# A change to a kernel

A Trainium2 kernel in raw Bass. Each change is traced through the code before it is run; then its result is given, and at the end why.

## The inputs

From the reference program:

~~~python
kernel_name = 'mk_decoder_postln_d2_seqx_r8_a5d8b7'
~~~

The reference program's inputs, by name, type and shape:

~~~text
x: float32 [8, 128, 512]
ctx_4096: float32 [8, 128, 512]
L0_attn_w1: float32 [512, 512]
L0_attn_w2: float32 [512, 512]
L0_attn_b2: float32 [512]
L0_attn_sparse_mask: float32 [512, 512]
L0_ffn_base_W: float32 [512, 512]
L0_ffn_router_W: float32 [8, 512]
L0_ffn_lora_A: float32 [8, 512, 16]
L0_ffn_lora_B: float32 [8, 16, 512]
L1_attn_in_proj_w: float32 [18560, 512]
L1_attn_conv_w: float32 [10240, 1, 4]
L1_attn_conv_b: float32 [10240]
L1_attn_dt_bias: float32 [128]
L1_attn_A_log: float32 [128]
L1_attn_D: float32 [128]
L1_attn_norm_w: float32 [8192]
L1_attn_out_proj_w: float32 [512, 8192]
L1_xattn_Wq: float32 [512, 4096]
L1_xattn_Wk: float32 [512, 1024]
L1_xattn_Wv: float32 [512, 1024]
L1_xattn_Wo: float32 [4096, 512]
L1_xattn_q_norm_w: float32 [128]
L1_xattn_k_norm_w: float32 [128]
L1_ffn_gate: float32 [8, 16]
L1_ffn_kernel: float32 [512, 512]
L1_ffn_bias: float32 [512]
L1_ffn_lora_A: float32 [16, 32, 512]
L1_ffn_lora_B: float32 [16, 512, 32]
L1_ffn_lora_A_shared: float32 [32, 512]
L1_ffn_lora_B_shared: float32 [512, 32]
~~~

## The kernel

This version passes the check below. Parts that the changes do not touch are left out, as marked.

~~~python
from contextlib import ExitStack
import concourse.bass as bass
from concourse import mybir
F32 = mybir.dt.float32
F32R = mybir.dt.float32r
ALU = mybir.AluOpType
ACT = mybir.ActivationFunctionType
AX = mybir.AxisListType
P = 128
NB = 8
S = 128
T = NB * S
D = 512
KD = D // P
HALF = T // 2
# ... lines 16 to 19 left out
HM, PM, NM, GM, KM = 128, 64, 128, 8, 4
INTER = HM * PM
JT = INTER // GM // P
HG = HM // GM
# ... lines 24 to 32 left out
START = 64
LAST = 6
class Core:
    def __init__(self, nc, ctx):
# ... lines 37 to 45 left out
        self.rstd = sb("rstd", [P, NB, 1])
# ... lines 47 to 53 left out
    def begin_at_start(self, counters):
        for handle in counters.values():
            self.nc.sync.sem_inc(handle, START)
# ... lines 57 to 61 left out
class NormSems:
    def __init__(self, c, tag):
# ... lines 64 to 67 left out
        self.rstd = c.sem(tag + "_norm_rstd")
# ... lines 69 to 77 left out
def norm_rstd(c, pool, s, b):
    pool.wait_ge(s.moments, b + 1)
    pool.tensor_scalar(c.rstd[:, b, :], c.moments[:, b, 1:2], 1e-5, None, ALU.add).then_inc(s.vareps, 1)
    pool.wait_ge(s.vareps, b + 1)
    pool.tensor_tensor(c.rstd[:, b, :], c.rstd[:, b, :], c.mhalf[:, 0:1], ALU.pow).then_inc(s.rstd, 1)
def norm_apply(c, v, s, b):
    v.wait_ge(s.rstd, b + 1)
    v.tensor_scalar(c.X[:, b, :], c.X[:, b, :], c.moments[:, b, 0:1], c.rstd[:, b, :],
                    ALU.subtract, ALU.mult).then_inc(s.normed, 1)
# ... lines 87 to 91 left out
        last = pe.transpose(bank[:, k * P:(k + 1) * P], c.X[:, b, k * P:(k + 1) * P], c.ident[:])
# ... lines 93 to 97 left out
def turned_lo(c, v, s, b, bank):
    v.wait_ge(s.hi, b + 1)
    v.tensor_tensor(c.XL[:, :, b * S:(b + 1) * S], bank[:, :].rearrange("p (k t) -> p k t", k=KD),
                    c.XH[:, :, b * S:(b + 1) * S].bitcast(F32), ALU.subtract).then_inc(s.lo, 1)
# ... lines 102 to 107 left out
def stage_masked_dense(c, x, w1, w2t, mask, b2, identity):
    nc = c.nc
    with ExitStack() as st:
# ... lines 111 to 126 left out
        with nc.Block() as block:
# ... lines 128 to 133 left out
            def _(act):
# ... lines 135 to 137 left out
                act.dma_start(B2[:], b2.rearrange("(o s) -> o s", o=1).broadcast_to([P, D])).then_inc(w_in, 16)
# ... lines 139 to 157 left out
            def _(v):
# ... lines 159 to 161 left out
                for k in range(KD):
                    v.wait_ge(product, k + 1)
                    v.tensor_tensor(A[:, k, :], c.bank[k][:, :], MASK[:, k, :], ALU.mult).then_inc(masked, 1)
                    v.wait_ge(attn_hi, k + 1)
                    v.tensor_tensor(AL[:, k, :], A[:, k, :], AH[:, k, :].bitcast(F32),
                                    ALU.subtract).then_inc(attn_lo, 1)
# ... lines 168 to 239 left out
    last = np.zeros((n, n))
# ... lines 241 to 243 left out
def stage_autocorrelation(c, ctx_dram, dft, nxt):
    nc = c.nc
    with ExitStack() as st:
# ... lines 247 to 263 left out
        q = sems(c, "b_", "dft_in const qf_ready qf_copied kf_ready spectra corr_ready corr_copied max8 less8 "
                          "max9 ninth less9 negmax exp picked rsum weights wt_ready wt_copied uf_ready "
                          "uf_copied wf_ready products out_ready next_in next_hi next_lo")
# ... lines 267 to 271 left out
        with nc.Block() as block:
# ... lines 273 to 283 left out
            def _(pe):
# ... lines 285 to 303 left out
                for b in range(NB):
# ... lines 305 to 322 left out
                    last.then_inc(q["out_ready"], 1)
# ... lines 324 to 327 left out
            def _(act):
                def spectra(b):
# ... lines 330 to 334 left out
                    if b >= 2:
                        act.wait_ge(q["exp"], b - 1)
# ... lines 337 to 348 left out
                    last.then_inc(q["exp"], 1)
# ... lines 350 to 367 left out
            def _(pool):
                pool.memset(L9[:], NEG).then_inc(q["const"], 1)
                for b in range(NB):
                    norm_rstd(c, pool, s, b)
                    if b == 1:
                        pool.wait_ge(q["next_hi"], 1)
                        pool.tensor_tensor(nxt["AL"][:], nxt["A"][:], nxt["AH"][:].bitcast(F32),
                                           ALU.subtract).then_inc(q["next_lo"], 1)
                    if b in (2, 3, 4, 5):
                        pool.wait_ge(q["next_hi"], b)
                        pool.tensor_tensor(nxt["WL"][:, b - 2, :], nxt["W"][:, b - 2, :],
                                           nxt["WH"][:, b - 2, :].bitcast(F32), ALU.subtract)\
                            .then_inc(q["next_lo"], 1)
            @block.vector
            def _(v):
                def spectra(b):
# ... lines 384 to 388 left out
                    v.tensor_tensor(P1[:, x, :], QS[:, x, :], c.bank[1][:, :], ALU.mult).then_inc(q["spectra"], 1)
                    v.wait_ge(q["kf_ready"], 2 * b + 2)
                    v.tensor_tensor(P2[:, x, :], QS[:, x, :], c.bank[2][:, :], ALU.mult).then_inc(q["spectra"], 1)
                def pick(b):
# ... lines 393 to 399 left out
                    if b:
                        v.wait_ge(q["exp"], b)
                    v.tensor_scalar(NM[:], M8[:, :, 0], -1.0, None, ALU.mult).then_inc(q["negmax"], 1)
# ... lines 403 to 416 left out
                    v.wait_ge(q["exp"], b + 1)
                    if b >= 2:
                        v.wait_ge(q["wt_ready"], b - 1)
                    for j in range(4):
                        v.scalar_tensor_tensor(cols(W[:, x, :], j), cols(R2, j), TAKEN, cols(E, j), ALU.is_le,
                                               ALU.mult, accum_out=SUM[:, j:j + 1]).then_inc(q["picked"], 1)
# ... lines 423 to 426 left out
                    v.tensor_tensor(wv, wv, RS[:].rearrange("p (j o) -> p j o", o=1).broadcast_to([P, 4, P]),
                                    ALU.mult).then_inc(q["weights"], 1)
# ... lines 429 to 431 left out
                for b in range(NB):
# ... lines 433 to 436 left out
                    if b:
                        v.wait_ge(q["out_ready"], b)
                    for i, (t, w) in enumerate(((AV, 5), (BV, 6), (BV, 5), (AV, 6))):
                        v.tensor_tensor(PR[:, i, :], t[:], c.bank[w][:, :], ALU.mult).then_inc(q["products"], 1)
# ... lines 441 to 444 left out
                    v.wait_ge(q["out_ready"], b + 1)
# ... lines 446 to 459 left out
def stage_routed_lora(c, w):
    nc = c.nc
    WH, WL, AH, AL, B = w["WH"], w["WL"], w["AH"], w["AL"], w["B"]
    with ExitStack() as st:
# ... lines 464 to 470 left out
        q = sems(c, "c_", "const low_ready logits max max2 negmax exp less2 picked rsum scaled mid "
                          "mt_ready mt_copied out_ready")
        s = NormSems(c, "c")
        with nc.Block() as block:
            @block.tensor
            def _(pe):
# ... lines 477 to 485 left out
                for b in range(NB):
# ... lines 487 to 499 left out
                    pe.matmul(c.bank[2 + b % 2][:, :], MT[:, b % 2, :], B[:], start=False,
                              stop=True).then_inc(q["out_ready"], 1)
# ... lines 502 to 505 left out
            def _(act):
                def exp(b):
                    act.wait_ge(q["negmax"], b + 1)
                    act.activation(EX[:, b, :], L[:, b, 0:E0], ACT.Exp, bias=NM[:, b:b + 1]).then_inc(q["exp"], 1)
                exp(0)
                for b in range(NB):
                    if b + 1 < NB:
                        exp(b + 1)
                    act.wait_ge(q["mt_ready"], b + 1)
                    if b >= 2:
                        act.wait_ge(q["out_ready"], b - 1)
# ... lines 517 to 526 left out
            def _(v):
                def route(b):
# ... lines 529 to 534 left out
                    v.tensor_scalar(NM[:, b:b + 1], M[:, b, 0:1], -1.0, None, ALU.mult).then_inc(q["negmax"], 1)
# ... lines 536 to 540 left out
                    v.wait_ge(q["exp"], b + 1)
                    v.scalar_tensor_tensor(WD[:, b, :], LR[:, b, 0:E0], TAKEN, EX[:, b, :], ALU.is_le, ALU.mult,
# ... lines 543 to 546 left out
                    v.tensor_scalar(WD[:, b, :], WD[:, b, :], RS[:, b:b + 1], SCALING0, ALU.mult,
                                    ALU.mult).then_inc(q["scaled"], 1)
# ... lines 549 to 551 left out
                    v.tensor_tensor(MID[:, b % 2, :].rearrange("p (e r) -> p e r", e=E0),
                                    low[:, 0:E0 * R0].rearrange("p (e r) -> p e r", e=E0),
                                    WD[:, b, :].rearrange("p (e o) -> p e o", o=1).broadcast_to([P, E0, R0]),
                                    ALU.mult).then_inc(q["mid"], 1)
                v.wait_ge(q["const"], 1)
                route(0)
                for b in range(NB):
# ... lines 559 to 562 left out
                    v.wait_ge(q["out_ready"], b + 1)
# ... lines 564 to 570 left out
def stage_mixer_dt(c, m, w_dt, dt_bias, a_log, params, rows):
    nc = c.nc
    with ExitStack() as st:
# ... lines 574 to 579 left out
        q = sems(c, "d0_", "in_ const w_hi w_lo x_ready u abs exp one log inverse rest ratio dt a adt sums "
                           "stored turned copied")
        with nc.Block() as block:
# ... lines 583 to 592 left out
            def _(pe):
                pe.wait_ge(q["w_lo"], 1)
                for h in range(2):
                    for k in range(KD):
                        t = slice(h * HALF, (h + 1) * HALF)
# ... lines 598 to 609 left out
            def _(act):
# ... lines 611 to 616 left out
                act.activation(EX[:], N[:], ACT.Exp, scale=-1.0).then_inc(q["exp"], 1)
# ... lines 618 to 630 left out
            def _(v):
                v.wait_ge(q["w_hi"], 1)
                v.tensor_tensor(WL[:], W[:], WH[:].bitcast(F32), ALU.subtract).then_inc(q["w_lo"], 1)
                for h in range(2):
                    v.wait_ge(q["x_ready"], h + 1)
                    v.tensor_scalar(U[:, h * HALF:(h + 1) * HALF], c.bank[h][:, :], BIAS[:], None,
                                    ALU.add).then_inc(q["u"], 1)
                v.wait_ge(q["exp"], 1)
                v.tensor_scalar(N[:], EX[:], 1.0, None, ALU.add).then_inc(q["one"], 1)
                v.wait_ge(q["log"], 1)
                v.scalar_tensor_tensor(N[:], N[:], -1.0, EX[:], ALU.add, ALU.subtract).then_inc(q["rest"], 1)
                v.wait_ge(q["inverse"], 1)
                v.wait_ge(q["rest"], 1)
                v.tensor_tensor(Z[:], Z[:], N[:], ALU.mult).then_inc(q["ratio"], 1)
                v.wait_ge(q["ratio"], 1)
                v.tensor_tensor(LN[:], LN[:], Z[:], ALU.subtract).then_inc(q["ratio"], 1)
# ... lines 647 to 652 left out
                v.tensor_scalar(Z[:], EX[:], A[:], -1.0, ALU.mult, ALU.mult).then_inc(q["adt"], 1)
                v.wait_ge(q["adt"], 1)
                v.wait_ge(q["const"], 4)
                for b in range(NB):
                    v.tensor_tensor_scan(N[:, b * S:(b + 1) * S], ONES[:], Z[:, b * S:(b + 1) * S], 0.0,
                                         ALU.mult, ALU.add).then_inc(q["sums"], 1)
                for i, dst in enumerate((m["DTT"], m["ACT"])):
                    v.wait_ge(q["turned"], i + 1)
                    for h in range(2):
                        v.tensor_copy(dst[:, 4 * h:4 * h + 4, :].rearrange("p b h -> p (b h)"),
                                      c.bank[2 + 2 * i + h][:, :]).then_inc(q["copied"], 1)
def stage_mixer(c, m, w_groups, wo_groups, rows):
    nc = c.nc
    with ExitStack() as st:
        def sb(name, shape, dt=F32):
            return st.enter_context(nc.sbuf_tensor(name, shape, dt))
        WR = sb("d_w", [P, WSLOT, KD, P])
        WH, WL = sb("d_w_hi", [P, WSLOT, KD, P], F32R), sb("d_w_lo", [P, WSLOT, KD, P], F32R)
        HS, GATE = sb("d_hs", [P, 2, T]), sb("d_gate", [P, 2, T])
        BC, GM_ = sb("d_bc", [P, 2, T]), sb("d_cb", [P, T])
        R = sb("d_decay", [P, 2, 2, T])
        XDT = sb("d_xdt", [P, NB, P])
        SQ, SQS = sb("d_sq", [P, JT, S]), sb("d_sq_sum", [P, 2, S])
        GT = sb("d_gated", [P, JT, T])
        GH, GL = sb("d_gated_hi", [P, 2, 4, S], F32R), sb("d_gated_lo", [P, 2, 4, S], F32R)
        WOR = sb("d_wo", [P, 2, D])
        WOH, WOL = sb("d_wo_hi", [P, JT, D], F32R), sb("d_wo_lo", [P, JT, D], F32R)
        ACG, DTG = sb("d_acg", [P, NB, HG]), sb("d_dtg", [P, NB, HG])
        PC, PD, PN = sb("d_conv", [P, NCONV, KM + 1]), sb("d_d", [P, JT]), sb("d_nw", [P, JT])
        VAR, RV = sb("d_var", [P, NB]), sb("d_rstd", [P, NB])
        w_in = [c.sem(f"d_w_in{i}") for i in range(WSLOT)]
# ... lines 684 to 690 stand in the diff
        def conv_item(i):
            return i if i < 2 else 1 + i // 2
        def is_gate(i):
            return i >= 3 and i % 2 == 1
        def wait_w_used(eng, g, i):
            if i < 0:
                g, i = g - 1, i + LPG
            if is_gate(i):
                eng.wait_ge(q["gate_ready"], START + g * (2 * JT) + 2 * ((i - 3) // 2) + 2)
            else:
                eng.wait_ge(q["conv_ready"], START + g * (2 * NCONV) + 2 * conv_item(i) + 2)
        def proj_bank(i, h):
            return c.bank[(0, 6)[i % 2] + h]
        def tokens(h):
            return slice(h * HALF, (h + 1) * HALF)
        def heads(ap, b0, j):
            return ap[:, b0:b0 + 4, 2 * j:2 * j + 2].rearrange("p b (h o) -> p b h o", o=1)\
                .broadcast_to([P, 4, 2, PM])
        WO_AFTER = {2: (0, 1), 3: (2,), 4: (3,), 5: (4,), 6: (5,), 7: (6, 7)}
        with nc.Block() as block:
            @block.sync
            def _(sp):
                def weight(g, i):
                    sp.wait_ge(q["w_split"], START + g * LPG + i - WSLOT + 1)
                    sp.dma_start(WR[:, i % WSLOT, :, :], w_groups[bass.ds(g, 1), i, :, :]
                                 .rearrange("o p (k n) -> p (o k) n", k=KD)).then_inc(w_in[i % WSLOT], 16)
                def group(g):
                    weight(g, 0)
                    weight(g, 1)
                    for j in range(JT):
                        weight(g, 2 + 2 * j)
                        weight(g, 3 + 2 * j)
                        sp.wait_ge(q["y_ready"], START + 2 * (g * JT + j - 1))
                        sp.dma_start(R[:, j % 2, :, :].rearrange("p h t -> p (h t)"),
                                     rows[bass.ds(g, 1), j, :].broadcast_to([P, 2 * T])
# ... lines 726 to 734 left out
            def _(pe):
                def project(g, i):
                    pe.wait_ge(q["w_split"], START + g * LPG + i + 1)
                    w = i % WSLOT
                    if i == 5:
                        pe.wait_ge(q["acc"], START + g * NB)
                    for h in range(2):
                        p, pg = (i - 2, g) if i >= 2 else (LPG + i - 2, g - 1)
                        if is_gate(p):
                            pe.wait_ge(q["gate"], START + pg * (2 * JT) + (p - 3) + h + 1)
                        else:
                            pe.wait_ge(q["tap"], START + 3 * (pg * (2 * NCONV) + 2 * conv_item(p) + h + 1))
                        for k in range(KD):
                            last = three_pass(pe, proj_bank(i, h)[:, :], WH[:, w, k, :], WL[:, w, k, :],
                                              c.XH[:, k, tokens(h)], c.XL[:, k, tokens(h)],
                                              k == 0, k == KD - 1)
                        last.then_inc(q["gate_ready"] if is_gate(i) else q["conv_ready"], 1)
                def cb(g):
                    pe.wait_ge(q["silu"], START + g * (2 * NCONV) + 4)
                    pe.wait_ge(q["skip"], START + 2 * g * JT)
                    for h in range(2):
# ... lines 756 to 759 left out
                        last.then_inc(q["cb_ready"], 1)
                def turn_hs(g, j):
                    for h in range(2):
                        pe.wait_ge(q["silu"], START + g * (2 * NCONV) + 2 * (2 + j) + h + 1)
                        pe.wait_ge(q["xdt"], START + 2 * (g * JT + j - 1) + h + 1)
# ... lines 765 to 767 left out
                        last.then_inc(q["hs_turned"], 1)
                def scan(g, j):
                    if j == 0:
                        pe.wait_ge(q["var"], START + g * NB)
                    for h in range(2):
                        pe.wait_ge(q["scores"], START + 2 * (g * JT + j) + h + 1)
                        pe.wait_ge(q["xdt"], START + 2 * (g * JT + j) + h + 1)
                        pe.wait_ge(q["skip"], START + 2 * (g * JT + j - 1) + h + 1)
                        for b in range(4 * h, 4 * h + 4):
                            for e in range(2):
                                last = pe.matmul(c.bank[2 + h][e * PM:(e + 1) * PM, (b % 4) * S:(b % 4 + 1) * S],
                                                 XDT[:, b, e * PM:(e + 1) * PM],
                                                 R[:, j % 2, e, b * S:(b + 1) * S], start=True, stop=True)
                        last.then_inc(q["y_ready"], 1)
                def out(g, last_group):
                    pe.wait_ge(q["wo_split"], START + (g + 1) * JT)
                    pe.wait_ge(q["gate"], START + (g + 1) * (2 * JT) + (0 if last_group else 2))
                    for b in range(NB):
                        pe.wait_ge(q["acc"], START + g * NB + b - 1)
                        for j in range(JT):
                            if j % 4 == 0:
                                pe.wait_ge(q["g_lo"], START + 2 * (g * NB + b) + j // 4 + 1)
# ... lines 790 to 792 left out
                            if j % 4 == 3:
                                last.then_inc(q["out_ready"], 1)
                        if b == 0:
                            pe.wait_ge(q["skip"], START + 2 * (g + 1) * JT)
                            if not last_group:
                                pe.wait_ge(q["cb"], START + 2 * (g + 2))
                        pe.wait_ge(q["sq_sum"], START + g * NB + b + 1)
                        pe.wait_ge(q["var"], START + g * NB + b)
                        pe.matmul(c.bank[2][:, 2 * b:2 * b + 2], SQS[:, b % 2, :], m["ONE2"][:], start=True,
                                  stop=True).then_inc(q["ssq_ready"], 1)
                        if last_group and b >= 3:
                            turn(c, pe, s, b - 3, c.bank[4])
                def group(g, last_group=False):
# ... lines 806 to 813 left out
                    if not last_group:
# ... lines 815 to 817 left out
                        cb(g + 1)
# ... lines 819 to 823 left out
                cb(0)
# ... lines 825 to 832 left out
            def _(act):
# ... lines 834 to 838 left out
                def wo_hi(g, i):
                    act.wait_ge(q["wo_scaled"], START + g * JT + i + 1)
                    act.wait_ge(q["out_ready"], START + 2 * g * NB)
                    act.activation(WOH[:, i, :], WOR[:, i % 2, :], ACT.Copy).then_inc(q["wo_hi"], 1)
                def evac(g, i):
                    n = conv_item(i)
                    for h in range(2):
                        act.wait_ge(q["conv_ready"], START + g * (2 * NCONV) + 2 * n + h + 1)
                        if n == 0 and h == 0:
                            act.wait_ge(q["conv_par"], START + g + 1)
                        if i < 2:
                            act.wait_ge(q["cb_ready"], START + 2 * g)
                            dst = BC[:, i, tokens(h)]
                        else:
                            j = n - 2
                            act.wait_ge(q["skip"], START + 2 * (g * JT + j - 1))
                            dst = HS[:, j % 2, tokens(h)]
                        act.activation(dst, proj_bank(i, h)[:, :], ACT.Identity, bias=PC[:, n, KM:KM + 1],
                                       scale=PC[:, n, KM - 1:KM]).then_inc(q["evac"], 1)
                def silu(g, i):
                    n = conv_item(i)
                    for h in range(2):
                        act.wait_ge(q["tap"], START + 3 * (g * (2 * NCONV) + 2 * n + h + 1))
                        dst = BC[:, i, tokens(h)] if i < 2 else HS[:, (n - 2) % 2, tokens(h)]
                        act.activation(dst, dst, ACT.Silu).then_inc(q["silu"], 1)
                def gate(g, j):
                    for h in range(2):
                        act.wait_ge(q["gate_ready"], START + g * (2 * JT) + 2 * j + h + 1)
                        act.wait_ge(q["gated"], START + 2 * (g * JT + j - 1))
# ... lines 868 to 874 stand in the diff
                    if b == 0:
                        act.wait_ge(q["gated"], START + 2 * (g + 1) * JT)
                    for x in range(2):
                        act.wait_ge(q["out_ready"], START + 2 * (g * NB + b - 1) + x + 1)
                        act.activation(GH[:, x, :, :], GT[:, 4 * x:4 * x + 4, b * S:(b + 1) * S],
                                       ACT.Copy).then_inc(q["g_hi"], 1)
                def gated_sq(g, b):
                    act.wait_ge(q["sq_sum"], START + g * NB + b)
                    act.activation(SQ[:, :, :], GT[:, :, b * S:(b + 1) * S], ACT.Square).then_inc(q["g_sq"], 1)
                def group(g, last_group=False):
                    for j in range(JT - 1):
                        i = 4 + 2 * j
                        w_hi(g, i + 1)
                        evac(g, i)
                        if i + 2 < LPG:
                            w_hi(g, i + 2)
                        elif not last_group:
                            w_hi(g + 1, 0)
                        silu(g, i)
                        gate(g, j + 1)
                        for k in WO_AFTER.get(j + 1, ()):
                            wo_hi(g, k)
                        exp(g, j + 1)
                    if not last_group:
                        w_hi(g + 1, 1)
                        evac(g + 1, 0)
                        w_hi(g + 1, 2)
                        evac(g + 1, 1)
                        w_hi(g + 1, 3)
                        evac(g + 1, 2)
                    gated_hi(g, 0)
                    if not last_group:
                        silu(g + 1, 0)
                        silu(g + 1, 1)
                        silu(g + 1, 2)
                        w_hi(g + 1, 4)
                        gate(g + 1, 0)
                        exp(g + 1, 0)
# ... lines 913 to 920 left out
                evac(0, 0)
                w_hi(0, 3)
                silu(0, 0)
                evac(0, 1)
                w_hi(0, 4)
                silu(0, 1)
                evac(0, 2)
                silu(0, 2)
                gate(0, 0)
                exp(0, 0)
                with act.Fori(0, GM - 1) as g:
                    group(g)
                group(GM - 1, True)
                for b in range(NB - 4, NB):
                    turned_hi(c, act, s, b, c.bank[4])
            @block.gpsimd
            def _(pool):
                def w_lo(g, i):
                    w = i % WSLOT
                    pool.wait_ge(q["w_hi"], START + g * LPG + i + 1)
                    pool.tensor_tensor(WL[:, w, :, :], WR[:, w, :, :], WH[:, w, :, :].bitcast(F32),
                                       ALU.subtract).then_inc(q["w_split"], 1)
                def wo(g, i):
                    if i == 0:
                        pool.wait_ge(q["wo_split"], START + g * JT)
                        pool.tensor_copy(PN[:], m["PAR"][:, bass.ds(g, 1), NCONV * (KM + 1) + JT:]
                                         .rearrange("p o n -> p (o n)")).then_inc(q["nw"], 1)
                        pool.wait_ge(q["nw"], START + g + 1)
                    pool.wait_ge(wo_in[i % 2], 16 * (g * (JT // 2) + i // 2 + 1))
                    pool.tensor_tensor(WOR[:, i % 2, :], WOR[:, i % 2, :], PN[:, i:i + 1].broadcast_to([P, D]),
                                       ALU.mult).then_inc(q["wo_scaled"], 1)
                    pool.wait_ge(q["wo_hi"], START + g * JT + i + 1)
                    pool.tensor_tensor(WOL[:, i, :], WOR[:, i % 2, :], WOH[:, i, :].bitcast(F32),
                                       ALU.subtract).then_inc(q["wo_split"], 1)
                def diff(g, j):
                    pool.wait_ge(rows_in[j % 2], 16 * (g * (JT // 2) + j // 2 + 1))
                    if j == 0:
                        pool.wait_ge(q["tok_par"], START + 2 * g + 2)
                    for h in range(2):
                        r = R[:, j % 2, :, tokens(h)].rearrange("p e (b t) -> p e b t", b=4)
                        a = ACG[:, 4 * h:4 * h + 4, 2 * j:2 * j + 2].rearrange("p b (e o) -> p e b o", o=1)
                        pool.tensor_tensor(r, r, a.broadcast_to([P, 2, 4, S]), ALU.subtract).then_inc(q["diff"], 1)
                def gated_lo(g, b):
                    for x in range(2):
                        pool.wait_ge(q["g_hi"], START + 2 * (g * NB + b) + x + 1)
                        pool.tensor_tensor(GL[:, x, :, :], GT[:, 4 * x:4 * x + 4, b * S:(b + 1) * S],
                                           GH[:, x, :, :].bitcast(F32), ALU.subtract).then_inc(q["g_lo"], 1)
                def rstd(g, b):
                    pool.wait_ge(q["var"], START + g * NB + b + 1)
                    pool.tensor_tensor(RV[:, b:b + 1], VAR[:, b:b + 1], c.mhalf[:, 0:1], ALU.pow).then_inc(q["rstd"], 1)
                def group(g, last_group=False):
                    for j in range(JT - 1):
                        i = 4 + 2 * j
                        w_lo(g, i + 1)
                        diff(g, j + 1)
                        if i + 2 < LPG:
                            w_lo(g, i + 2)
                        elif not last_group:
                            w_lo(g + 1, 0)
                        for k in WO_AFTER.get(j + 1, ()):
                            wo(g, k)
                    if not last_group:
                        w_lo(g + 1, 1)
                        w_lo(g + 1, 2)
                        diff(g + 1, 0)
                        w_lo(g + 1, 3)
                    gated_lo(g, 0)
                    if not last_group:
                        w_lo(g + 1, 4)
                    for b in range(1, NB + 1):
                        if b < NB:
                            gated_lo(g, b)
                        rstd(g, b - 1)
# ... lines 994 to 997 left out
                diff(0, 0)
# ... lines 999 to 1004 left out
            def _(v):
                def tables(g):
                    v.wait_ge(q["evac"], START + g * (2 * NCONV))
                    v.wait_ge(q["tap"], START + 3 * g * (2 * NCONV))
                    v.wait_ge(q["diff"], START + 2 * g * JT)
                    v.wait_ge(q["xdt"], START + 2 * g * JT)
                    v.tensor_copy(PC[:].rearrange("p n k -> p (n k)"), m["PAR"][:, bass.ds(g, 1), 0:NCONV * (KM + 1)]
                                  .rearrange("p o n -> p (o n)")).then_inc(q["conv_par"], 1)
                    v.tensor_copy(ACG[:], m["ACT"][:, :, bass.ds(g * HG, HG)]).then_inc(q["tok_par"], 1)
                    v.tensor_copy(DTG[:], m["DTT"][:, :, bass.ds(g * HG, HG)]).then_inc(q["tok_par"], 1)
                    v.wait_ge(q["conv_par"], START + g + 1)
                    v.wait_ge(q["tok_par"], START + 2 * g + 2)
                def skip_table(g):
                    v.tensor_copy(PD[:], m["PAR"][:, bass.ds(g, 1), NCONV * (KM + 1):NCONV * (KM + 1) + JT]
                                  .rearrange("p o n -> p (o n)")).then_inc(q["d_par"], 1)
                def conv(g, i):
                    n = conv_item(i)
                    for h in range(2):
                        item = g * (2 * NCONV) + 2 * n + h
                        dst = BC[:, i, tokens(h)] if i < 2 else HS[:, (n - 2) % 2, tokens(h)]
                        dst = dst.rearrange("p (b t) -> p b t", b=4)
                        src = proj_bank(i, h)[:, :].rearrange("p (b t) -> p b t", b=4)
                        v.wait_ge(q["evac"], START + item + 1)
                        for back in range(1, KM):
                            if back > 1:
                                v.wait_ge(q["tap"], START + 3 * item + back - 1)
                            v.scalar_tensor_tensor(dst[:, :, back:], src[:, :, :S - back],
                                                   PC[:, n, KM - 1 - back:KM - back], dst[:, :, back:],
                                                   ALU.mult, ALU.add).then_inc(q["tap"], 1)
                def cb_mask(g):
                    for h in range(2):
                        v.wait_ge(q["cb_ready"], START + 2 * g + h + 1)
                        v.tensor_tensor(GM_[:, tokens(h)].rearrange("p (b t) -> p b t", b=4),
# ... lines 1038 to 1048 stand in the diff
                        v.wait_ge(q["y_ready"], START + 2 * (g * JT + j - 1) + h + 1)
                        v.tensor_tensor(XDT[:, 4 * h:4 * h + 4, :].rearrange("p b (e n) -> p b e n", e=2),
                                        c.bank[4 + h][:, :].rearrange("p (b e n) -> p b e n", b=4, e=2),
                                        heads(DTG, 4 * h, j), ALU.mult).then_inc(q["xdt"], 1)
                def scores(g, j):
                    if j == 0:
                        v.wait_ge(q["cb"], START + 2 * g + 2)
# ... lines 1056 to 1063 stand in the diff
                        v.wait_ge(q["g_lo"], START + 2 * g * NB)
                        v.wait_ge(q["g_sq"], START + g * NB)
                    for h in range(2):
                        n = 2 * (g * JT + j) + h
                        gt = GT[:, j, tokens(h)]
                        v.wait_ge(q["y_ready"], START + n + 1)
                        v.scalar_tensor_tensor(gt, HS[:, j % 2, tokens(h)], PD[:, j:j + 1], c.bank[2 + h][:, :],
                                               ALU.mult, ALU.add).then_inc(q["skip"], 1)
                        v.wait_ge(q["skip"], START + n + 1)
                        v.wait_ge(q["gate"], START + n + 1)
                        v.tensor_tensor(gt, gt, GATE[:, j % 2, tokens(h)], ALU.mult).then_inc(q["gated"], 1)
                def acc(g, last_group):
                    for b in range(NB + 1):
                        if b < NB:
                            v.wait_ge(q["g_sq"], START + g * NB + b + 1)
                            v.wait_ge(q["ssq_ready"], START + g * NB + b - 1)
                            v.tensor_reduce(SQS[:, b % 2, :], SQ[:].rearrange("p j t -> p t j"), AX.X, ALU.add)\
                             .then_inc(q["sq_sum"], 1)
                        if b:
                            v.wait_ge(q["rstd"], START + g * NB + b)
                            v.wait_ge(q["out_ready"], START + 2 * (g * NB + b))
                            v.scalar_tensor_tensor(c.X[:, b - 1, :], c.bank[6 + (b - 1) % 2][:, :], RV[:, b - 1:b],
                                                   c.X[:, b - 1, :], ALU.mult, ALU.add).then_inc(q["acc"], 1)
                        if b and last_group:
                            v.wait_ge(q["acc"], START + g * NB + b)
                            v.bn_stats(c.stats[:, b - 1, :], c.X[:, b - 1, :]).then_inc(s.stats, 1)
                            v.wait_ge(s.stats, b)
                            v.bn_aggr(c.moments[:, b - 1, :], c.stats[:, b - 1, :]).then_inc(s.moments, 1)
                        if last_group and 4 <= b < NB:
                            turned_lo(c, v, s, b - 4, c.bank[4])
                        if b < NB:
                            v.wait_ge(q["ssq_ready"], START + g * NB + b + 1)
                            v.wait_ge(q["rstd"], START + g * NB + b)
                            v.tensor_scalar(VAR[:, b:b + 1], c.bank[2][:, 2 * b:2 * b + 1], 1.0 / (JT * P), 1e-5,
                                            ALU.mult, ALU.add).then_inc(q["var"], 1)
                        if last_group and b >= 2:
                            norm_apply(c, v, s, b - 2)
# ... lines 1101 to 1107 stand in the diff
                    if not last_group:
                        tables(g + 1)
                        conv(g + 1, 0)
                    gated(g, JT - 1)
# ... lines 1112 to 1118 stand in the diff
                        xdt(g + 1, 0)
                        scores(g + 1, 0)
                    acc(g, last_group)
                tables(0)
# ... lines 1123 to 1129 stand in the diff
                with v.Fori(0, GM - 1) as g:
                    group(g)
                group(GM - 1, True)
                norm_apply(c, v, s, NB - 1)
                for b in range(NB - 4, NB):
                    turned_lo(c, v, s, b, c.bank[4])
def layer1_mixer(c, a):
    nc = c.nc
    rows = nc.dram_tensor("running_sums", (GM, JT, 2 * T), F32).ap()
    with ExitStack() as st:
        def sb(name, shape):
            return st.enter_context(nc.sbuf_tensor(name, shape, F32))
        m = dict(DTT=sb("m_dt", [P, NB, HM]), ACT=sb("m_sums", [P, NB, HM]),
                 PAR=sb("m_par", [P, GM, NCONV * (KM + 1) + 2 * JT]), MASK=sb("m_mask", [P, S]),
                 ONE2=sb("m_one2", [P, 2]))
        stage_mixer_dt(c, m, a["L1_w_dt"], a["L1_attn_dt_bias"], a["L1_attn_A_log"], a["L1_params"],
                       rows.rearrange("g j (e t) -> (g j e) t", e=2))
        c.end_stage()
        stage_mixer(c, m, a["L1_w_groups"], a["L1_wo_groups"], rows)
        c.end_stage()
def stage_cross_attention(c, ctx_dram, w_heads, norm_w):
    nc = c.nc
    NI = 2 + 2 * GQ
    K_ITEM, V_ITEM, Q_ITEM, O_ITEM = 2, 3, (0, 1, 4, 5), 6
    NQ = 2 * GQ
    with ExitStack() as st:
# ... lines 1156 to 1165 left out
        SQ = sb("e_q_sq", [P, 2, HALF])
# ... lines 1167 to 1179 left out
        q = sems(c, "e_", "w_hi w_split kv_proj k_sq k_var k_rk k_norm k_turned k_hi k_lo v_hi v_lo q_proj q_sq "
                          "q_hi q_lo q_ssq q_var rq scored max negmax exp rsum probs pt_ready pt_hi pt_lo o_ready "
                          "o_hi o_lo out_ready acc")
# ... lines 1183 to 1192 left out
        def half(n):
            return slice((n % 2) * HALF, (n % 2 + 1) * HALF)
        with nc.Block() as block:
# ... lines 1196 to 1210 left out
            def _(pe):
# ... lines 1212 to 1232 left out
                def q_ssq(kh, n):
                    pe.wait_ge(q["q_sq"], START + kh * NQ + n + 1)
                    if n == 0:
                        pe.wait_ge(q["exp"], START + 4 * kh * NB)
# ... lines 1237 to 1264 left out
                def score(kh, b):
# ... lines 1266 to 1269 left out
                    pe.wait_ge(q["exp"], START + 4 * (kh * NB + b))
# ... lines 1271 to 1292 left out
                def out(kh, b):
# ... lines 1294 to 1296 left out
                    pe.wait_ge(q["acc"], START + kh * NB + b)
# ... lines 1298 to 1300 left out
                    last.then_inc(q["out_ready"], 1)
# ... lines 1302 to 1363 left out
            def _(act):
# ... lines 1365 to 1369 left out
                def w_hi(kh, i):
                    act.wait_ge(w_in[i % 2], (kh * (NI // 2) + i // 2 + 1) * 16)
                    if i >= O_ITEM:
                        act.wait_ge(q["out_ready"], START + kh * NB)
# ... lines 1374 to 1401 left out
                def exp(kh, b):
# ... lines 1403 to 1405 left out
                    for h in range(GQ):
                        col = h * NB + b
                        act.activation(PR[:, b % 2, h, :], c.bank[2 + h // 2][:, (h % 2) * KV:(h % 2 + 1) * KV],
                                       ACT.Exp, bias=NM[:, b % 2, h:h + 1], scale=RQ[:, col:col + 1],
                                       accum_out=SUM[:, b % 2, h:h + 1]).then_inc(q["exp"], 1)
# ... lines 1411 to 1415 left out
                def o_hi(kh, b):
                    act.wait_ge(q["o_ready"], START + kh * NB + b + 1)
                    act.wait_ge(q["out_ready"], START + kh * NB + b)
                    act.activation(OH[:].rearrange("p h t -> p (h t)"), c.bank[6][:, :], ACT.Copy).then_inc(q["o_hi"], 1)
                def queries_and_first_keys(kh):
# ... lines 1421 to 1434 left out
                    exp(kh, 0)
                def turn_(kh, last):
                    for b in range(NB - 2):
                        evac_kv(kh, b + 2)
                        probs_hi(kh, b)
                        exp(kh, b + 1)
# ... lines 1441 to 1449 left out
                    exp(kh, 7)
# ... lines 1451 to 1477 left out
            def _(pool):
                pool.memset(ONES[:], 1.0).then_inc(const, 1)
                def w_lo(kh, i):
# ... lines 1481 to 1483 left out
                    pool.tensor_tensor(lo, WR[:, i % 2, :], hi.bitcast(F32), ALU.subtract).then_inc(q["w_split"], 1)
                def k_power(kh, b):
                    pool.wait_ge(q["k_var"], START + kh * NB + b + 1)
                    pool.tensor_tensor(RK[:, b % 2, :], RK[:, b % 2, :], c.mhalf[:, 0:1].broadcast_to([P, 2]),
                                       ALU.pow).then_inc(q["k_rk"], 1)
                def q_power(kh, h):
                    pool.wait_ge(q["q_var"], START + kh * GQ + h + 1)
                    r = RQ[:, h * NB:(h + 1) * NB]
                    pool.tensor_tensor(r, r, c.mhalf[:, 0:1].broadcast_to([P, NB]), ALU.pow).then_inc(q["rq"], 1)
# ... lines 1493 to 1525 left out
            def _(v):
                for b in range(NB):
                    v.wait_ge(ct["hi"], b + 1)
                    v.tensor_tensor(CL[:, :, b * S:(b + 1) * S], c.bank[6 + b % 2][:, :]
                                    .rearrange("p (k t) -> p k t", k=KD),
                                    CH[:, :, b * S:(b + 1) * S].bitcast(F32), ALU.subtract).then_inc(ct["lo"], 1)
                v.wait_ge(const, 17)
                def q_lo(kh, n):
                    v.wait_ge(q["q_hi"], START + NQ * kh + n + 1)
                    v.scalar_tensor_tensor(QL[:, n // 2, half(n)], c.bank[n % 2][:, :], NW[:, 0:1],
                                           QH[:, n // 2, half(n)].bitcast(F32), ALU.mult, ALU.subtract)\
                     .then_inc(q["q_lo"], 1)
                def q_var(kh, h):
                    v.wait_ge(q["q_ssq"], START + NQ * kh + 2 * h + 2)
                    if h == 0:
                        v.wait_ge(q["exp"], START + 4 * kh * NB)
                        v.wait_ge(q["negmax"], START + kh * NB)
                    v.tensor_scalar(RQ[:, h * NB:(h + 1) * NB],
                                    c.bank[2][:, 2 * h * NB:2 * (h + 1) * NB].rearrange("p (n o) -> p n o", o=2)[:, :, 0],
                                    1.0, 1e-6 * HD, ALU.mult, ALU.add).then_inc(q["q_var"], 1)
                def v_lo(kh, b):
                    v.wait_ge(q["v_hi"], START + kh * NB + b + 1)
                    v.tensor_tensor(VL[:, b % 4, :, :], side(kv_bank(b), 1), VH[:, b % 4, :, :].bitcast(F32),
                                    ALU.subtract).then_inc(q["v_lo"], 1)
                def k_var(kh, b):
                    v.wait_ge(q["k_sq"], START + 2 * (kh * NB + b) + 2)
                    v.tensor_scalar(RK[:, b % 2, :], RK[:, b % 2, :], 1.0 / HD, 1e-6, ALU.mult, ALU.add)\
                     .then_inc(q["k_var"], 1)
                def k_norm(kh, b):
# ... lines 1555 to 1557 left out
                    v.tensor_tensor(KN[:, b % 2, :, :], side(kv_bank(b), 0),
                                    RK[:, b % 2, :].rearrange("p (s o) -> p s o", o=1).broadcast_to([P, 2, HD]),
                                    ALU.mult).then_inc(q["k_norm"], 1)
                def k_lo(kh, b):
                    v.wait_ge(q["k_hi"], START + kh * NB + b + 1)
                    v.scalar_tensor_tensor(KL[:, b % 2, :], kv_bank(b)[:, 0:KV], NW[:, 1:2],
                                           KH[:, b % 2, :].bitcast(F32), ALU.mult, ALU.subtract)\
                     .then_inc(q["k_lo"], 1)
                def softmax_max(kh, b):
# ... lines 1567 to 1575 left out
                    v.wait_ge(q["exp"], START + 4 * (kh * NB + b - 1))
                    v.scalar_tensor_tensor(NM[:, x, :], MX[:, x, :], -1.0,
                                           RQ[:].rearrange("p (h b) -> p b h", b=NB)[:, b, :], ALU.mult,
                                           ALU.mult).then_inc(q["negmax"], 1)
                def softmax_sum(kh, b):
                    v.wait_ge(q["exp"], START + 4 * (kh * NB + b) + 4)
# ... lines 1582 to 1584 left out
                    v.tensor_tensor(PR[:, b % 2, :, :], PR[:, b % 2, :, :],
                                    RS[:, b % 2, :].rearrange("p (h o) -> p h o", o=1).broadcast_to([P, GQ, KV]),
                                    ALU.mult).then_inc(q["probs"], 1)
                def probs_lo(kh, b):
                    for k in range(2):
                        v.wait_ge(q["pt_hi"], START + 2 * (kh * NB + b) + k + 1)
                        v.tensor_tensor(PTL[:, k, :], c.bank[4 + k][:, :], PTH[:, k, :].bitcast(F32),
                                        ALU.subtract).then_inc(q["pt_lo"], 1)
                def o_lo(kh, b):
                    v.wait_ge(q["o_hi"], START + kh * NB + b + 1)
                    v.tensor_tensor(OL[:].rearrange("p h t -> p (h t)"), c.bank[6][:, :],
                                    OH[:].rearrange("p h t -> p (h t)").bitcast(F32), ALU.subtract).then_inc(q["o_lo"], 1)
                def acc(kh, b, last):
                    v.wait_ge(q["out_ready"], START + kh * NB + b + 1)
                    v.tensor_tensor(c.X[:, b, :], c.X[:, b, :], c.bank[7][:, :], ALU.add)\
                     .then_inc(q["acc"], 1)
                    if last:
                        v.wait_ge(q["acc"], START + kh * NB + b + 1)
# ... lines 1603 to 1629 left out
                def turn_(kh, last):
                    for b in range(NB - 2):
# ... lines 1632 to 1637 left out
                        if b:
                            acc(kh, b - 1, last)
# ... lines 1640 to 1644 left out
                    acc(kh, 5, last)
                    if last:
# ... lines 1647 to 1650 left out
                        acc(kh, 6, last)
# ... lines 1652 to 1658 left out
                        acc(kh, 7, last)
# ... lines 1660 to 1663 left out
                    else:
# ... lines 1665 to 1668 left out
                        acc(kh, 6, last)
# ... lines 1670 to 1673 left out
                        acc(kh, 7, last)
# ... lines 1675 to 1683 left out
def stage_mixed_lora(c, kern, bias, gate, sel, lora_a, lora_b, a_shared_t, b_shared_t, out):
# ... lines 1685 to 1687 left out
    with ExitStack() as st:
# ... lines 1689 to 1700 left out
        q = sems(c, "f_", "in_ la_in mix_in mix w_hi w_lo am adapters bt_ready bt low_ready mid out_ready "
                          "biased stored bs_in")
        s = NormSems(c, "f")
        with nc.Block() as block:
            @block.sync
            def _(sp):
                sp.dma_start(SEL[:], sel).then_inc(q["mix_in"], 16)
                sp.dma_start(LA[:], lora_a).then_inc(q["la_in"], 16)
                for dst, src in ((AT[:, :, RL:], a_shared_t.rearrange("(k p) r -> p k r", p=P)),
                                 (W[:], kern.rearrange("(k p) n -> p k n", p=P)),
                                 (BIAS[:], bias.rearrange("(o n) -> o n", o=1).broadcast_to([P, D]))):
# ... lines 1712 to 1720 left out
            def _(pe):
# ... lines 1722 to 1747 left out
                for b in range(NB):
# ... lines 1749 to 1758 left out
                    pe.matmul(bank[:, :], MID[:, b % 2, :], BT[:, b % 2, :], start=False, stop=True)\
                      .then_inc(q["out_ready"], 1)
            @block.scalar
            def _(act):
                for t in range(NT):
                    for n in range(P // RL):
                        act.dma_start(GATE[n * RL:(n + 1) * RL, t, :],
                                     gate[t * (P // RL) + n:t * (P // RL) + n + 1, :].broadcast_to([RL, NB])
# ... lines 1767 to 1770 left out
                for b in range(NB):
                    act.wait_ge(q["bt_ready"], b // 4 + 1)
                    if b >= 2:
                        act.wait_ge(q["out_ready"], b - 1)
# ... lines 1775 to 1785 left out
            def _(v):
                v.wait_ge(q["mix_in"], 16 * (1 + NT * (P // RL)))
                for t in range(NT):
                    v.tensor_tensor(MIX[:, t, :, :], SEL[:].rearrange("p (o r) -> p o r", o=1).broadcast_to([P, NB, RL]),
                                    GATE[:, t, :].rearrange("p (b o) -> p b o", o=1).broadcast_to([P, NB, RL]),
                                    ALU.mult).then_inc(q["mix"], 1)
                v.wait_ge(q["w_hi"], 1)
                v.tensor_tensor(WL[:], W[:], WH[:].bitcast(F32), ALU.subtract).then_inc(q["w_lo"], 1)
                v.wait_ge(q["in_"], n_in)
                for k in range(KD):
                    v.wait_ge(q["am"], k + 1)
                    v.tensor_copy(ATF[:, k, :, 0:RL], c.bank[k][:, 0:NB * RL].rearrange("p (b r) -> p b r", b=NB))
                    last = v.tensor_copy(ATF[:, k, :, RL:], AT[:, k, RL:].rearrange("p (o r) -> p o r", o=1)
                                         .broadcast_to([P, NB, RL]))
                last.then_inc(q["adapters"], 1)
                for b in range(NB):
                    if b:
                        norm_apply(c, v, s, b - 1)
                    v.wait_ge(q["out_ready"], b + 1)
# ... lines 1805 to 1839 left out
def layout(inputs, np):
# ... lines 1841 to 1861 left out
    skip = np.repeat(g["L1_attn_D"], PM).reshape(GM, JT, P)
    norm = g["L1_attn_norm_w"].reshape(GM, JT, P)
    a["L1_params"] = np.concatenate([conv.transpose(2, 0, 1, 3).reshape(P, GM, -1), skip.transpose(2, 0, 1),
# ... lines 1865 to 1890 left out
~~~

## The check

Each version is built for the chip and then run in the instruction-level simulator with its race detector on. The run must end, and the outputs must be finite and agree with the reference within bounds. A version can fail by a data race, a semaphore race, a deadlock, NaN or inf, wrong values, a read of memory that it has not written, or a refusal by the build. The simulator fills memory that was never written with NaN and refuses most reads of bytes that still belong to an earlier tile.

## Change 1, to the kernel above

~~~diff
--- before.py
+++ after.py
@@ -684,7 +684,7 @@
         wo_in = [c.sem(f"d_wo_in{i}") for i in range(2)]
         rows_in = [c.sem(f"d_rows_in{i}") for i in range(2)]
         q = sems(c, "d_", "w_hi w_split wo_scaled wo_hi wo_split nw conv_par d_par tok_par conv_ready gate_ready "
-                          "cb_ready clamped hs_turned y_ready out_ready ssq_ready evac silu gate exp "
+                          "cb_ready hs_turned y_ready out_ready ssq_ready evac silu gate exp "
                           "g_hi g_sq sq_sum tap cb diff xdt scores skip gated var acc g_lo rstd")
         c.begin_at_start(q)
         s = NormSems(c, "d")
@@ -868,7 +868,7 @@
                         act.activation(GATE[:, j % 2, tokens(h)], proj_bank(3, h)[:, :], ACT.Silu).then_inc(q["gate"], 1)
                 def exp(g, j):
                     for h in range(2):
-                        act.wait_ge(q["clamped"], START + 2 * (g * JT + j) + h + 1)
+                        act.wait_ge(q["diff"], START + 2 * (g * JT + j) + h + 1)
                         r = R[:, j % 2, :, tokens(h)]
                         act.activation(r, r, ACT.Exp).then_inc(q["exp"], 1)
                 def gated_hi(g, b):
@@ -1038,11 +1038,6 @@
                                         c.bank[2 + h][:, :].rearrange("p (b t) -> p b t", b=4),
                                         m["MASK"][:].rearrange("p (o t) -> p o t", o=1).broadcast_to([P, 4, S]),
                                         ALU.mult).then_inc(q["cb"], 1)
-                def clamp(g, j):
-                    for h in range(2):
-                        v.wait_ge(q["diff"], START + 2 * (g * JT + j) + h + 1)
-                        r = R[:, j % 2, :, tokens(h)]
-                        v.tensor_scalar(r, r, 0.0, None, ALU.min).then_inc(q["clamped"], 1)
                 def xdt(g, j):
                     for h in range(2):
                         v.wait_ge(q["hs_turned"], START + 2 * (g * JT + j) + h + 1)
@@ -1056,8 +1051,9 @@
                     for h in range(2):
                         v.wait_ge(q["exp"], START + 2 * (g * JT + j) + h + 1)
                         r = R[:, j % 2, :, tokens(h)]
-                        v.tensor_tensor(r, r, GM_[:, tokens(h)].rearrange("p (o t) -> p o t", o=1)
-                                        .broadcast_to([P, 2, HALF]), ALU.mult).then_inc(q["scores"], 1)
+                        v.scalar_tensor_tensor(r, r, 1.0, GM_[:, tokens(h)].rearrange("p (o t) -> p o t", o=1)
+                                               .broadcast_to([P, 2, HALF]), ALU.min, ALU.mult)\
+                         .then_inc(q["scores"], 1)
                 def gated(g, j):
                     if j == 0:
                         v.wait_ge(q["d_par"], START + g + 1)
@@ -1101,7 +1097,6 @@
                 def group(g, last_group=False):
                     for j in range(JT - 1):
                         conv(g, 4 + 2 * j)
-                        clamp(g, j + 1)
                         gated(g, j)
                         xdt(g, j + 1)
                         scores(g, j + 1)
@@ -1112,7 +1107,6 @@
                     if not last_group:
                         conv(g + 1, 1)
                         conv(g + 1, 2)
-                        clamp(g + 1, 0)
                         v.wait_ge(q["skip"], START + 2 * (g + 1) * JT)
                         skip_table(g + 1)
                         cb_mask(g + 1)
@@ -1123,7 +1117,6 @@
                 skip_table(0)
                 for i in range(3):
                     conv(0, i)
-                clamp(0, 0)
                 cb_mask(0)
                 xdt(0, 0)
                 scores(0, 0)
~~~

### Trace

1. Hunks in order.
 - The semaphore `clamped` leaves the name list.
 - ScalarE `exp(g, j)` waits on `diff` instead of `clamped`, with the same threshold; it touches R slot `j % 2`, both heads, token half h.
 - `clamp` (VectorE, in-place min with 0.0 on R) is deleted.
 - `scores` becomes `scalar_tensor_tensor(r, r, 1.0, GM_ broadcast, ALU.min, ALU.mult)`.
 - Three calls of `clamp` go: in the j loop, before `skip_table(g + 1)`, and in the prologue.

2. The semaphore list. The printed uses of `clamped` are the wait in `exp` and the increment in `clamp`, and both are gone. The other `q[...]` names still appear in the list. One semaphore fewer is allocated, so space does not grow.

3. The count in `exp`. `diff` on GpSimd does, per (g, j), two `pool.tensor_tensor(r, r, a..., ALU.subtract).then_inc(q["diff"], 1)`.
 - At g=0, j=0, h=0 the wait is 64+0+0+1 = 65, met by the first diff, which writes tokens 0 to 511 of both heads of slot 0. h=1 waits 66.
 - At g=3, j=4 (JT = 128*64/8/128 = 8) the waits are 64+2*28+1 = 121 and 122, which are diffs 57 and 58.
 - At g=7, j=7 they are 64+126+1 = 191 and 192, the last two.
 - GpSimd alone increments after the start value, in program order of j. Each value has one meaning, and the increment rides on the instruction that writes the bytes, so its data has landed. No semaphore race follows here.

4. Does R have another accessor without an order? For slot `j % 2` the chain is: DMA into R, `rows_in`, diff, `exp`, `scores` (waits `exp` at +h+1), PE `scan` (waits `scores` at +h+1), `y_ready`. The refill waits `y_ready >= START + 2 * (g * JT + j - 1)`: at j=2 that is 66, both halves of scan 0. Scan 0 was the last reader of slot 0, so the refill is ordered. VectorE formerly stood between diff and exp; exp now follows diff directly.

5. Did other code lean on the removed `v.wait_ge(q["diff"], ...)`? `tables(g)` overwrites ACG, which diff reads. It keeps its own `v.wait_ge(q["diff"], START + 2 * g * JT)`: for g=1 that is 80, all 16 diffs of group 0. So that overwrite stays ordered. `cb_mask`, `xdt` and `skip_table` touch GM_, XDT and PD, none of which diff reads or writes.

6. Did ScalarE lean on `clamped` as news of VectorE's progress? `clamp(g, j+1)` stood after `conv(g, 4+2j)`.
 - `evac` into HS waits `skip >= START + 2 * (g * JT + j - 1)`. That covers gated(j-2), which read this slot; behind it stand `y_ready`, `xdt` and `hs_turned`, so PE's transpose read is covered too.
 - `silu` waits `tap`, `gate` waits `gated`, `gated_hi` at b=0 waits `gated`, and `evac` of item 0 waits `conv_par`.
 Each of these accesses has its own wait.

7. Is there a cycle? ScalarE's exp needs diff; diff needs `rows_in` and, at j=0, `tok_par`. `tok_par` comes from `tables(g + 1)`, which precedes the `conv(g + 1, ...)` calls in `group`. VectorE's scores needs exp as before. The edges diff to VectorE to exp became diff to exp, and VectorE no longer stops before `gated`. Edges were only shortened, so no new deadlock arises.

8. Is the new instruction legal? Its inputs are R and GM_, both SBUF tensors of 128 partitions starting at partition 0, so the two-SBUF-input quadrant warning in the Trainium skill's Vector engine page does not apply. The scalar 1.0 is an immediate. Shapes are [128, 2, 512], with GM_ broadcast over the head dimension. Output equals in0 exactly, element by element, with no shifted overlap. `scores(g, 0)` still waits `cb >= START + 2*g + 2` before reading GM_, and later j of the group read the same table. It passes.

9. Is the arithmetic equal? Since exp is increasing, min(exp(d), 1) equals exp(min(d, 0)) for every d, and an overflow to +inf becomes 1 under the min before the multiply. A masked entry becomes 1 * 0 = 0. If R is finite or +inf after exp, the final scores are finite and right.

10. What does exp now write? In `stage_mixer_dt` the scan is a running sum of Z = EX * A * -1.0 over each 128-token block. The removed min at 0.0 indicates that one triangle has d > 0, and the mask kills it. That triangle's d reaches the decay over up to 127 tokens. fp32 exp overflows above about 88.7. With dt near softplus(0) = 0.69 and A near 1, 127 tokens already give about 88; larger A, or dt above that, passes the limit. The inputs' ranges and the lines building A are left out, so the size is an estimate, but with 128 heads and 8 blocks some entry above 88.7 is likely.

11. Is such an inf harmless? On values, step 9 says yes: `ALU.min` removes it one instruction later. But `act.activation(r, r, ACT.Exp)` itself stores inf into R in SBUF. The check lists "NaN or inf" as a failure and demands finite outputs; whether it inspects every instruction's result is not printed. Before the change the exponent was at most 0, so R never held inf.

12. Weighing. Ordering, counts, legality and final values close. The one exposed place is the unclamped `ACT.Exp`, whose masked entries probably overflow before the min. If an inf on the way counts, the first failure is there, at an early exp of the mixer; if only outputs count, the min in `scores` closes it. The forecast leans to the intermediate inf being reported.

Verdict before the run: it produces NaN or inf (chance of passing: 42 in 100).

### Result

The version produced NaN or inf.

~~~text
NonfiniteError: dt.float32@d_decay_set:[[4096, 128], [1024, 2], [1, 512]]_acted has 39119 nonfinite elements, 29.845428466796875%
~~~

## Trying a fix

Steps 10 to 12 found it: `ACT.Exp` on R (`d_decay`, [128, 2, 512]) left 39119 of 131072 values nonfinite, 29.8%. The exponent needs its bound before `exp`, and the change wants it off VectorE; on GpSimd, min(r, a) - a equals min(r - a, 0) exactly.

~~~diff
--- before.py
+++ after.py
@@ -685,5 +685,5 @@
         rows_in = [c.sem(f"d_rows_in{i}") for i in range(2)]
         q = sems(c, "d_", "w_hi w_split wo_scaled wo_hi wo_split nw conv_par d_par tok_par conv_ready gate_ready "
-                          "cb_ready hs_turned y_ready out_ready ssq_ready evac silu gate exp "
+                          "cb_ready clamped hs_turned y_ready out_ready ssq_ready evac silu gate exp "
                           "g_hi g_sq sq_sum tap cb diff xdt scores skip gated var acc g_lo rstd")
         c.begin_at_start(q)
@@ -960,4 +960,6 @@
                         r = R[:, j % 2, :, tokens(h)].rearrange("p e (b t) -> p e b t", b=4)
                         a = ACG[:, 4 * h:4 * h + 4, 2 * j:2 * j + 2].rearrange("p b (e o) -> p e b o", o=1)
+                        pool.tensor_tensor(r, r, a.broadcast_to([P, 2, 4, S]), ALU.min).then_inc(q["clamped"], 1)
+                        pool.wait_ge(q["clamped"], START + 2 * (g * JT + j) + h + 1)
                         pool.tensor_tensor(r, r, a.broadcast_to([P, 2, 4, S]), ALU.subtract).then_inc(q["diff"], 1)
                 def gated_lo(g, b):
~~~

Every exponent is now at most 0, so `exp` writes at most 1 and the min in `scores` changes nothing. `clamped` counts one per half on GpSimd, reaching 192 as before the change; `diff` keeps its counts and completes after the new min, so ACG and R stay ordered. The semaphore total returns to the passing kernel's. The remaining risk is a build objection to min on GpSimd or a fault of the fused `scores` instruction in the simulator, where it has not yet run; both look small. Chance of passing: 88 in 100.

The patched version was refused by the build.

~~~text
AssertionError: tensor_tensor on nc.gpsimd: min with in0 dt.float32, in1 dt.float32 and out dt.float32 has no Pool-engine datapath: with a floating-point out the Pool engine runs only pow, or add, subtract and mult on floating-point inputs (neuron-cc: NCC_IBIR766 "the Pool engine only supports pow/add/subtract/mult for float TensorTensor", or NCC_IXCG966 / NCC_IXCG083 when in0 is a 32- or 64-bit integer); use nc.vector.tensor_tensor
  line 1143, in layer1_mixer: stage_mixer(c, m, a["L1_w_groups"], a["L1_wo_groups"], rows)
  line 936, in stage_mixer: @block.gpsimd
  line 1000, in _: diff(0, 0)
  line 962, in diff: pool.tensor_tensor(r, r, a.broadcast_to([P, 2, 4, S]), ALU.min).then_inc(q["clamped"], 1)
~~~

### A second try, on top of the first

The run shows that the first try's patch fell short; its cause is not refuted, because the build stopped before any simulation. Line 962, called by `diff(0, 0)`, gives GpSimd a float32 `tensor_tensor` with `ALU.min`, and the message allows that engine only pow, add, subtract and mult there. The diff on GpSimd can go back to its one subtract. The bound still has to come before `ACT.Exp`, and the change wants it outside VectorE. ScalarE can supply it: `Relu` with scale -1.0 stores max(-d, 0), and `Exp` with scale -1.0 then takes exp(min(d, 0)) exactly as the former clamp gave it. The second activation reads what the first wrote in place, so it needs a wait on the first's completion; `clamped` serves for that.

~~~diff
--- before.py
+++ after.py
@@ -871,5 +871,7 @@
                         act.wait_ge(q["diff"], START + 2 * (g * JT + j) + h + 1)
                         r = R[:, j % 2, :, tokens(h)]
-                        act.activation(r, r, ACT.Exp).then_inc(q["exp"], 1)
+                        act.activation(r, r, ACT.Relu, scale=-1.0).then_inc(q["clamped"], 1)
+                        act.wait_ge(q["clamped"], START + 2 * (g * JT + j) + h + 1)
+                        act.activation(r, r, ACT.Exp, scale=-1.0).then_inc(q["exp"], 1)
                 def gated_hi(g, b):
                     if b == 0:
@@ -960,6 +962,4 @@
                         r = R[:, j % 2, :, tokens(h)].rearrange("p e (b t) -> p e b t", b=4)
                         a = ACG[:, 4 * h:4 * h + 4, 2 * j:2 * j + 2].rearrange("p b (e o) -> p e b o", o=1)
-                        pool.tensor_tensor(r, r, a.broadcast_to([P, 2, 4, S]), ALU.min).then_inc(q["clamped"], 1)
-                        pool.wait_ge(q["clamped"], START + 2 * (g * JT + j) + h + 1)
                         pool.tensor_tensor(r, r, a.broadcast_to([P, 2, 4, S]), ALU.subtract).then_inc(q["diff"], 1)
                 def gated_lo(g, b):
~~~

The exponent is at most 0 again, so no stored value exceeds 1. ScalarE alone raises `clamped`, once per half, and waits for that same count before the next rise, so the counts run from 65 to 192 without a race or a deadlock. `diff` and `exp` keep their meaning for every other waiter. The new risks are a refusal of `Relu` or of the fused instruction in `scores`, neither of which has yet run; both look small. Chance of passing: 88 in 100.

The patched version passed the check.

The pass confirms that bounding the exponent before `ACT.Exp` clears the message, and that `Relu` and the fused `scores` are accepted; the patched version was not run on a chip. It cures the fault. It gives up the removal of `clamped` and adds a dependent ScalarE pass per half; the min in `scores` now has nothing to bound. The last forecast's "no stored value exceeds 1" is false: `Relu` stores max(-d, 0), which can.

## Why change 1 failed

The rule that decides the case is that the result of an activation must be finite, even where it is only an intermediate one. It comes from the message. Before the change, `clamp` protected these lines: its min with 0.0 stood before exp, which then had nothing to overflow on. A min with 1.0 after exp comes too late for that rule.

By the code's arithmetic min(inf, 1.0) is 1.0 before the mask multiplies, so a chip's values are likely unharmed and only the checker objects; not run.

The trace in hindsight. The forecast was right, and steps 10 and 11 decided it. Step 10 estimated the size, since the input ranges and the lines building A are left out; its "likely" proved modest against the reported count. Step 11 left open whether intermediate results are inspected; the message settles that this activation's is.

Recounted: JT is 8, the refill wait at j=2 is 66, `tables` waits 80 for g=1, and the last exp waits are 191 and 192. Step 8 is borne out as far as the check goes: the patched version keeps the fused instruction in `scores` and passed. Step 9's finite final values are not refuted, but no run tested them with an inf in R, because the patched version never forms one there.

To carry over. When a clamp is moved from before an exponential to after it, check the exponential's own stored result for overflow, masked entries included: here the checker rejected it although a later min would bound the value.
